# A change to a kernel

A Trainium2 kernel in raw Bass. Each change is traced through the code before it is run; then its result is given, and at the end why.

## The inputs

From the reference program:

~~~python
kernel_name = 'mk_seq_preln_d2_jaxref_r8_9f075a'
~~~

The reference program's inputs, by name, type and shape:

~~~text
L0_attn_x: float32 [1, 1024, 512]
L0_attn_Wqkv: float32 [512, 384]
L0_attn_bqkv: float32 [384]
L0_attn_Wo: float32 [128, 512]
L0_attn_bo: float32 [512]
L0_ffn_w1: float32 [1792, 512]
L0_ffn_mean_w1: float32 [1792, 512]
L0_ffn_w2: float32 [512, 1792]
L0_ffn_mean_w2: float32 [512, 1792]
L0_ffn_w3: float32 [1792, 512]
L0_ffn_mean_w3: float32 [1792, 512]
L1_attn_q_a_w: float32 [512, 192]
L1_attn_q_a_norm_w: float32 [192]
L1_attn_q_b_w: float32 [192, 6144]
L1_attn_kv_a_w: float32 [512, 128]
L1_attn_kv_a_norm_w: float32 [64]
L1_attn_kv_b_w: float32 [64, 8192]
L1_attn_o_w: float32 [4096, 512]
L1_attn_idx_wq_w: float32 [512, 2048]
L1_attn_idx_wk_w: float32 [512, 128]
L1_attn_idx_weights_w: float32 [512, 16]
L1_ffn_lora_A: float32 [8, 16, 512]
L1_ffn_lora_B: float32 [8, 512, 16]
L1_ffn_W: float32 [512, 512]
L1_ffn_bias: float32 [512]
L1_ffn_lora_weights: float32 [8]
~~~

## The kernel

This version passes the check below. Parts that the changes do not touch are left out, as marked.

~~~python
from contextlib import ExitStack
import numpy as np
import concourse.bass as bass
from concourse import mybir
F32 = mybir.dt.float32
F32R = mybir.dt.float32r
BF16 = mybir.dt.bfloat16
I8 = mybir.dt.int8
ALU = mybir.AluOpType
ACT = mybir.ActivationFunctionType
AXX = mybir.AxisListType.X
P = 128
S = 1024
HID = 512
NT = S // P
NK = HID // P
D0 = 128
INTER = 1792
NI = INTER // P
HEADS, NOPE, ROPE, VD = 32, 128, 64, 128
QKD = NOPE + ROPE
QR, KR = 192, 64
IDXH, IDXD, TOPK = 16, 128, 128
PAIRS = HEADS // 2
LATW = QR + KR + ROPE + IDXH
LORA_N, LORA_R, LORA_SCALE = 8, 16, 2.0
EPS = 1e-5
BIG = 1.0e30
FUTURE = -3.0e38
TAKEN = -3.3e38
LIFT, SHRINK = 3.2e38, 1.0e-8
WCHUNKS = 2 * NI + 16
RING = []
for _c in range(WCHUNKS):
    _slot = _c % 4
    _users = [_n for _n in range(_c) if RING[_n][0] == _slot]
    RING.append((_slot, _users[-1] if _users else None, len(_users)))
DOWN_CHUNKS = {0: 2, 1: 3, 2: 3, 3: 3, 4: 3, 5: 2}
W2_FROM = NI // 2
TRI = [P * (t * (t + 1) // 2) for t in range(NT + 1)]
# ... lines 41 to 46 stand in the diff
              "P8 F0 F1 P9 F2 F3 P10 P11 M0 P12 L0 M1 P13 L1 M2 P14 L2 P15 M3 L3".split()]
TAIL_ACT = {8: "F0 F1", 9: "F2 F3", 11: "E0 E1", 12: "R0 E2", 13: "R1 E3", 14: "R2"}
LAT_AT = 9
def ds(start, size):
    return bass.ds(start, size)
def items(order):
    return [(step[0], int(step[1:])) for step in order.split()]
ATT_PE = items("S0 S1 V0 V1 V2 V3 Z0 S2 V4 V5 V6 V7 T0 S3 T1 S4 T2 S5 T3 S6 O0 T4 S7 Y0 Y1 T5 Y2 T6 Y3 T7 O1 "
               "Y4 Y5 Y6 Y7")
ATT_ACT = items("C1 S0 S1 C2 V0 C1 S2 C2 V1 T0 C1 T1 S3 C1 T2 S4 C1 T3 S5 C2 S6 C2 O0 T4 C1 S7 C1 T5 C2 T6 C2 T7 O1")
ATT_DVE = items("S0 S1 V0 B0 S2 V1 T0 S3 T1 S4 T2 S5 T3 S6 O0 T4 S7 Y0 Y1 T5 Y2 T6 Y3 T7 O1 Y4 Y5 Y6 Y7")
FIRST_CHUNKS = {3: 4, 7: 2}
ADD_AT = {16: 0, 20: 4}
PE_ORDER = """T9 Q0+ S11 T10 V0 S12 T11 Q1+ T12 S13 T13 V1 T14 S14 T15 S15 T16 T17 V2 S0+ T18 T19 S1+ Q2+ T20 T21 S2+ S3+
    T22 T23 Q3+ S4+ T0+ V3 T1+ T2+ S5+ S6+ T3+ S7+ Y0 Y1 T4+ T5+ Y2 S8+ S9+ T6+ T7+ Y3 S10+ T8+"""
DVE_ORDER = """C4 S10 T8 Q0+ T9 T10 S11 T11 V0 S12 T12 C5 S13 Q1+ C6 T13 V1 T14 S14 T15 S15 T16 T17 C7 S0+ T18 T19 S1+ V2
    T20 T21 S2+ C0+ S3+ T22 T23 Q2+ C1+ T0+ Q3+ S4+ V3 T1+ S5+ S6+ C2+ S7+ T2+ T3+ C3+ Y0 T4+ Y1 T5+ Y2 S8+ T6+
    T7+ S9+ Y3"""
ACT_ORDER = """T10 T11 V0 T12 R0+ S11 S12 S13 T13 V1 T14 T15 S14 T16 T17 S15 T18 V2 T19 R1+ T20 T21 S0+ S1+ T22 W0 T23 S2+
    S3+ T0+ V3 T1+ R2+ W1 S4+ S5+ T2+ S6+ T3+ S7+ T4+ R3+ T5+ T6+ S8+ T7+ S9+ T8+ S10+ T9+"""
POOL_ORDER = """S8 S9 G0+ S10 S11 S12 R0+ G1+ S13 S14 S15 R1+ S0+ S1+ W0 S2+ G2+ S3+ W1 G3+ S4+ S5+ R2+ S6+ R3+ S7+"""
LAST_PE = """T9 S11 T10 V0 S12 T11 T12 S13 T13 V1 T14 S14 T15 S15 T16 T17 V2 T18 T19 A0 T20 A1 T21 A3 T22 T23 A2
    B0 B1 B2 B3 V3"""
# ... lines 70 to 74 left out
    for step in order.split():
# ... lines 76 to 94 left out
def build(nc, x_in, wqkv, bqkv, wo, bo, w1, m1, w2, m2, w3, m3, qa, qan, qb, kva, kvan, kvb, ow,
          iwq, iwk, iww, lA, lB, lW, lbias, lcoef, cos_q, sin_q, cos_k, sin_k, out,
          wq_d, wuvo_d, wfin_d):
    ctx = ExitStack()
    with ctx:
        def sem(name):
            return ctx.enter_context(nc.semaphore(name))
        def sbin(scope, name, shape, dt=F32):
            return scope.enter_context(nc.sbuf_tensor(name, shape, dt))
        def sb(name, shape, dt=F32):
            return sbin(ctx, name, shape, dt)
        x = sb("x", [P, NT * HID])
# ... lines 107 to 118 left out
        row_bc = sb("row_bc", [P, HID])
        n_scope = ExitStack()
        xn_t = sbin(n_scope, "xn_t", [P, 2, HID])
        n_scope.close()
        oT = sb("oT", [P, 2, HID], F32R)
# ... lines 124 to 126 left out
        w_scope = ExitStack()
        base = [sbin(w_scope, f"base{m}", [P, NI * 512]) for m in range(2)]
        q_scope = ExitStack()
        attn_raw = sbin(q_scope, "attn_raw", [P, NK * 3 * D0 + HID])
        bo_bc = sbin(q_scope, "bo_bc", [P, HID])
# ... lines 132 to 136 left out
        q_scope.close()
# ... lines 138 to 141 left out
        a_scope = ExitStack()
# ... lines 143 to 147 left out
        wo_h = sbin(a_scope, "wo_h", [P, HID], F32R)
        wo_l = sbin(a_scope, "wo_l", [P, HID], F32R)
# ... lines 150 to 152 left out
        a_scope.close()
        f_scope = ExitStack()
# ... lines 155 to 161 left out
        f_scope.close()
        xn1 = p0[:, 0:2, :].rearrange("p a s -> p (a s)").rearrange("p (t n) -> p t n", t=4)
        weff2 = (weff[:, 2, :], p0[:, 2, 0:512])
        w_scope.close()
        l_scope = ExitStack()
# ... lines 167 to 172 left out
        i_scope = ExitStack()
        iw = sbin(i_scope, "iw", [P, NT, IDXH])
# ... lines 175 to 184 left out
        t_scope = ExitStack()
        wlat_h = sbin(t_scope, "wlat_h", [P, NK, LATW], F32R)
        wlat_l = sbin(t_scope, "wlat_l", [P, NK, LATW], F32R)
        wlat_raw = sbin(t_scope, "wlat_raw", [P, NK, LATW])
        lat = sbin(t_scope, "lat", [P, NT, LATW])
        latn = sbin(t_scope, "latn", [P, NT, 384])
        lat_sq = sbin(t_scope, "lat_sq", [P, NT, QR])
        norm_bc = sbin(t_scope, "norm_bc", [P, QR + KR])
        cosk = sbin(t_scope, "cosk", [P, NT, ROPE // 2])
        sink = sbin(t_scope, "sink", [P, NT, ROPE // 2])
        rope_t = sbin(t_scope, "rope_t", [P, 2, NT, ROPE // 2])
        t_scope.close()
        r_scope = ExitStack()
        qb_raw = sbin(r_scope, "qb_raw", [P, 2, 2, 2 * QKD])
        kvb_raw = sbin(r_scope, "kvb_raw", [KR, 2, 512])
        ow_raw = (sbin(r_scope, "ow_raw", [P, 2, HID])[:], xn_t[:])
        qbT = sbin(r_scope, "qbT", [P, 2, QR])
        kvbT = sbin(r_scope, "kvbT", [P, 4, KR])
        pr_out = sbin(r_scope, "pr_out", [P, 2, 512 + HID])
        pr_hl = sbin(r_scope, "pr_hl", [P, 2, 512 + HID], F32R)
        lA_sb = sbin(r_scope, "lA_sb", [P, HID])
        lB_sb = sbin(r_scope, "lB_sb", [P, NK, P])
        lBT = sbin(r_scope, "lBT", [P, HID])
# ... lines 208 to 215 stand in the diff
        i_scope.close()
        h_scope = ExitStack()
        wq_h = sbin(h_scope, "wq_h", [P, 2, 2, 256], F32R)
        wq_l = sbin(h_scope, "wq_l", [P, 2, 2, 256], F32R)
        rop = sbin(h_scope, "rop", [P, 2, 2, 512])
        qc_h0 = sbin(h_scope, "qc_h0", [P, 2, S], F32R)
        qc_l0 = sbin(h_scope, "qc_l0", [P, 2, S], F32R)
        wuvo_h = sbin(h_scope, "wuvo_h", [P, 2, HID], F32R)
        wuvo_l = sbin(h_scope, "wuvo_l", [P, 2, HID], F32R)
        qc_h = [qc_h0, sbin(h_scope, "qc_h1", [P, 2, S], F32R)]
        qc_l = [qc_l0, sbin(h_scope, "qc_l1", [P, 2, S], F32R)]
        pm = sbin(h_scope, "pm", [P, 4, S])
        smx = sbin(h_scope, "smx", [P, 48])
        pTa_h = sbin(h_scope, "pTa_h", [P, 4, 512], F32R)
        pTa_l = sbin(h_scope, "pTa_l", [P, 4, 512], F32R)
        ol_f = sbin(h_scope, "ol_f", [P, 2, 512])
        ol_h = sbin(h_scope, "ol_h", [P, 2, S], F32R)
        ol_l = sbin(h_scope, "ol_l", [P, 2, S], F32R)
        wfin_h, wfin_l = (t[:].rearrange("p a s -> p (a s)").rearrange("p (k n) -> p k n", k=NK)
                          for t in (qc_h[0], qc_l[0]))
        h_scope.close()
        l_scope.close()
        def sems(prefix, names):
            return [sem(prefix + n) for n in names.split()]
        ld_a, ld_l, ld_e = sems("ld_", "a l e")
        ld_x = sems("ld_x", "0 1")
        ix_slot = sems("ix_", "ld0 ld1 ld2")
        ld_w = sems("ld_w", "0 1 2 3")
        consts, phase, st_out = sem("consts"), sem("phase"), sem("st_out")
        ln_xn, ln_tr, ln_hi, ln_lo = sems("ln_", "xn tr hi lo")
        rs_v, rs_s = sems("rs_", "v s")
        at_rv, at_rs, at_w, at_proj, at_q, at_qkv, at_vhi, at_v, at_b = sems("at_", "rv rs w proj q qkv vhi v b")
        at_wo, at_bv, at_z, at_zb = sems("at_", "wo bv z zb")
        at_s, at_max, at_exp, at_tr, at_hi, at_lo = sems("at_", "s max exp tr hi lo")
        at_o, at_ohi, at_ot, at_y, at_x = sems("at_", "o ohi ot y x")
        wt_d, wt_abs, wt_tot = sems("wt_", "d abs tot")
        ff_we, ff_tr, ff_hi, ff_lo = sems("ff_", "we tr hi lo")
        ff_we2, ff_tr2, ff_w2 = sems("ff_", "we2 tr2 w2")
        ff_gate, ff_up, ff_silu, ff_mul = sems("ff_", "gate up silu mul")
        fd_whi, fd_w, fd_hhi, fd_h, fd_mm, ff_y, ff_x = sems("fd_", "whi w hhi h mm y x")
        lt_ld, lt_w, lt_mm, lt_ev, lt_norm, lt_tr, lt_hi, lt_lo = sems("lt_", "ld w mm ev norm tr hi lo")
# ... lines 257 to 262 stand in the diff
        pr_st = sems("pr_st", "0 1")
        pr_pe = sem("pr_pe")
        hd_ldq, hd_ldu = sems("hd_ldq", "0 1"), sems("hd_ldu", "0 1")
        hd_go, hd_wz, hd_q, hd_ev, hd_mc, hd_rc, hd_rot, hd_qhi, hd_qlo = sems("hd_", "go wz q ev mc rc rot qhi qlo")
        hd_s, hd_max, hd_exp, hd_rec, hd_p, hd_tr, hd_hi, hd_lo = sems("hd_", "s max exp rec p tr hi lo")
        hd_o, hd_ocp, hd_of, hd_ohi, hd_olo, hd_y, hd_x = sems("hd_", "o ocp of ohi olo y x")
        en_ld, en_tb, en_bt, en_mm, en_f, en_hi, en_lo, en_st = sems("en_", "ld tb bt mm f hi lo st")
        en_rs, hd_last, en_bias, en_y, en_o, en_c = sems("en_", "rs last bias y o c")
        block = ctx.enter_context(nc.Block())
        def reach(e, signal, count):
            if count > 0:
                e.wait_ge(signal, count)
        def meet(e, n):
            e.drain().then_inc(phase, 1)
            e.wait_ge(phase, 5 * n)
        def f(ap):
            return ap.bitcast(F32)
        def mm3(pe, dst, lh, ll, rh, rl, start, stop):
            pe.matmul(dst, lh, rl, start=start, stop=False)
            pe.matmul(dst, ll, rh, start=False, stop=False)
            return pe.matmul(dst, lh, rh, start=False, stop=stop)
        def tile(t):
            return slice(t * P, (t + 1) * P)
        def xt(t):
            return x[:, t * HID:(t + 1) * HID]
# ... lines 288 to 290 left out
        def index_tiles(step):
            phase, head = divmod(step, IDXH)
            tiles = INDEX_TILES[phase]
            first = IDXH * sum(map(len, INDEX_TILES[:phase])) + head * len(tiles)
# ... lines 295 to 297 left out
        def score(n, t):
            return two_banks(score_bank(n), (t + 1) * P)
        def slot_free(n):
            return n - 3 if n < 48 else max(48, n - 1)
        def acc_of(t):
            return acc[:, TRI[t] - P:TRI[t + 1] - P]
# ... lines 304 to 327 left out
        def _(sp):
# ... lines 329 to 335 left out
            sp.dma_start(bo_bc[:], row(bo, HID)).then_inc(ld_a, 16)
            pairs = ((w1, m1), (w3, m3), (w2, m2))
            for chunk in range(WCHUNKS):
# ... lines 339 to 344 left out
                else:
                    c = slice((s % 4) * 448, (s % 4) * 448 + 448)
# ... lines 347 to 357 left out
            for a, w, src in ((0, QR, qa), (QR, KR + ROPE, kva), (QR + KR + ROPE, IDXH, iww)):
# ... lines 359 to 361 left out
            def load_index(step):
# ... lines 363 to 366 left out
                sp.dma_start(iwq_raw[:, step % 3],
                             iwq.rearrange("(k p) n -> p k n", p=P)[:, :, ds(step % IDXH * IDXD, IDXD)])\
# ... lines 369 to 387 left out
            def load_final(part):
                if part < NK:
                    sp.dma_start(lB_sb[:, part, :].rearrange("p (n r) -> p n r", n=LORA_N),
                                 lB[:, tile(part), :].rearrange("n p r -> p n r")).then_inc(en_ld, 16)
                elif part < NK + LORA_N:
                    n = part - NK
                    sp.dma_start(lc_col[n * LORA_R:(n + 1) * LORA_R, :], row(lcoef[n:n + 1], 1, LORA_R)).then_inc(en_ld, 16)
                elif part == NK + LORA_N:
                    sp.dma_start(lA_sb[:], lA.rearrange("n r d -> (n r) d")).then_inc(en_ld, 16)
                elif part == NK + LORA_N + 1:
                    sp.dma_start(lW_sb[:], lW.rearrange("(k p) n -> p k n", p=P)).then_inc(en_ld, 16)
            def store_pair(j):
                sp.wait_ge(pr_sp, j + 1)
                part = f(pr_buf[j % 2])
                sp.dma_start(wq_d[:, 0:P, ds(j * 256, 256)].rearrange("m p n -> p m n"), part[:, :, 0:256])\
                    .then_inc(pr_st[j % 2], 16)
                sp.dma_start(wq_d[:, P:QR, ds(j * 256, 256)].rearrange("m p n -> p m n"),
                             part[0:QR - P, :, 256:512]).then_inc(pr_st[j % 2], 16)
                sp.dma_start(wuvo_d[:, ds(j * P, P), :].rearrange("m p n -> p m n"), part[:, :, 512:1024])\
                    .then_inc(pr_st[j % 2], 16)
            def load_wq(pair):
                cols, slot = ds(pair * 256, 256), pair % 2
                for m, dst in enumerate((wq_h, wq_l)):
                    sp.dma_start(f(dst[:, slot, 0, :]), wq_d[m, 0:P, cols]).then_inc(hd_ldq[slot], 16)
                    sp.dma_start(f(dst[0:KR, slot, 1, :]), wq_d[m, P:QR, cols]).then_inc(hd_ldq[slot], 16)
                sp.dma_start(f(wq_h[KR:P, slot, 1, :]), wq_d[0, P:QR, cols]).then_inc(hd_ldq[slot], 16)
            def load_wuvo(pair):
                for m, dst in enumerate((wuvo_h, wuvo_l)):
                    sp.dma_start(f(dst[:, pair % 2, :]), wuvo_d[m, ds(pair * P, P), :]).then_inc(hd_ldu[pair % 2], 16)
            for step in range(2, STEPS + 8):
                if step < STEPS:
                    load_index(step)
                if step == 19:
                    sp.wait_ge(lt_lo, NT)
                    load_pair(0)
                    load_pair(1)
                if step - 4 in PAIR_AT:
                    load_pair(PAIR_AT[step - 4] + 2)
                if step - 8 in PAIR_AT:
                    store_pair(PAIR_AT[step - 8])
                if step >= 24:
                    load_final(step - 24)
            for m in range(2):
                sp.wait_ge(pr_st[m], 48)
            sp.wait_ge(ix_acc, 7 * IDXH)
            load_wq(0)
            load_wq(1)
            for j in range(LATER, PAIRS):
                if j + 2 < PAIRS:
                    load_pair(j + 2)
                if j > LATER:
                    store_pair(j - 1)
                if j == LATER + 2:
                    sp.wait_ge(en_lo, NK)
                    for m, src in enumerate((wfin_h, wfin_l)):
                        sp.dma_start(wfin_d[m], f(src).rearrange("p k n -> p (k n)")).then_inc(en_st, 16)
            store_pair(PAIRS - 1)
            sp.wait_ge(tk_mask, 5)
            load_wuvo(0)
            for m in range(2):
                sp.wait_ge(pr_st[m], 48 * PAIRS // 2)
            sp.wait_ge(en_st, 32)
            sp.drain().then_inc(hd_go, 1)
            for pair in range(1, PAIRS):
                if pair + 1 < PAIRS:
                    sp.wait_ge(hd_q, 4 * pair)
                    load_wq(pair + 1)
                if pair >= 2:
                    sp.wait_ge(hd_y, 4 * pair)
                load_wuvo(pair)
            sp.wait_ge(hd_s, 16 * (PAIRS - 1))
            for m, dst in enumerate((wfin_h, wfin_l)):
                sp.dma_start(f(dst).rearrange("p k n -> p (k n)"), wfin_d[m]).then_inc(ld_e, 16)
            sp.dma_start(row_bc[:], row(lbias, HID)).then_inc(ld_e, 16)
# ... lines 462 to 466 left out
        def _(pool):
# ... lines 468 to 482 left out
            def output_weights():
                pool.tensor_copy(wo_h[:], attn_raw[:, NK * 3 * D0:])
                pool.tensor_scalar(bv_f[:], ones[:], bq_col[:, 2:3], 0.0, ALU.mult, ALU.add)
# ... lines 486 to 490 left out
            def bias_rows(first):
                pool.wait_ge(at_zb, 1)
                for t in range(first, first + 4):
                    pool.tensor_tensor(xt(t), xt(t), bo_bc[:], ALU.add)
# ... lines 495 to 501 left out
                    output_weights()
                if chunk in ADD_AT:
                    bias_rows(ADD_AT[chunk])
                pool.wait_ge(ld_w[RING[chunk][0]], 32 * (RING[chunk][2] + 1))
                pool.tensor_tensor(slot, slot, base[m][:, s * width:(s + 1) * width], ALU.subtract).then_inc(wt_d, 1)
            pool.wait_ge(lt_ld, 48)
            pool.tensor_copy(wlat_h[:], wlat_raw[:])
            pool.drain()
            pool.tensor_tensor(wlat_l[:], wlat_raw[:], f(wlat_h[:]), ALU.subtract).then_inc(lt_w, 1)
            pool.wait_ge(ik_ld, 16)
            pool.tensor_copy(iwq_h[:, 1], iwq_raw[:, 2])
            pool.drain()
            pool.tensor_tensor(iwq_l[:, 1], iwq_raw[:, 2], f(iwq_h[:, 1]), ALU.subtract).then_inc(ik_w, 1)
            pool.memset(mbias[:, 0:P], 0.0)
            pool.drain()
            pool.affine_select(out=mbias[:, 0:P], in_=mbias[:, 0:P], compare_op=ALU.is_ge, fill=BIG, base=0,
                               pattern=[[-1, P]], channel_multiplier=1).then_inc(ix_mask, 1)
            def index_weights_lo(step):
                pool.wait_ge(ix_wh, step + 1)
                pool.tensor_tensor(iwq_l[:, step % 2], iwq_raw[:, step % 3], f(iwq_h[:, step % 2]),
                                   ALU.subtract).then_inc(ix_w, 1)
            def drop_later(phase):
                pool.wait_ge(ix_acc, (48, 80, 112)[phase])
                for t in INDEX_TILES[phase]:
# ... lines 526 to 531 stand in the diff
                pool.tensor_tensor(iqT_l[:, step % 2, 0:hi - lo], iq_f[:, step % 2, 0:hi - lo],
                                   f(iqT_h[:, step % 2, 0:hi - lo]), ALU.subtract).then_inc(ix_qlo, 1)
            def lat_rotate(o):
                kp = lat[:, :, QR + KR:QR + KR + ROPE].rearrange("p t (i two) -> p t i two", two=2)
                kt = latn[:, :, 256:384].rearrange("p t (a b c) -> p t a b c", a=2, b=2)
                pool.tensor_tensor(rope_t[:, 0], kp[:, :, :, o], cosk[:], ALU.mult)
                pool.tensor_tensor(rope_t[:, 1], kp[:, :, :, 1 - o], sink[:], ALU.mult)
                pool.drain()
                pool.tensor_tensor(kt[:, :, o, 0, :], rope_t[:, 0], rope_t[:, 1], ALU.add if o else ALU.subtract)\
                    .then_inc(lt_rot, 1)
                pool.drain()
            def lat_values():
                lv = latn[:, :, 256:384].rearrange("p t (a b c) -> p t a b c", a=2, b=2)[:, :, :, 1, :]
                vt = v3[:].rearrange("p t (m a c) -> p t m a c", m=3, a=2)
                pool.wait_ge(lt_norm, 1)
                pool.tensor_copy(vt[:, :, 0], lv)
                pool.tensor_copy(vt[:, :, 2], lv)
                pool.drain()
                pool.tensor_tensor(vt[:, :, 1], lv, f(vt[:, :, 0]), ALU.subtract).then_inc(lt_v, 1)
            def topk_mask(phase):
                for k, t in enumerate(INDEX_TILES[phase]):
                    pool.wait_ge(tk_rep, (45, 78)[phase] + k + 1)
                    pool.tensor_scalar(mbias[:, TRI[t]:TRI[t + 1]], acc_of(t), TAKEN, BIG, ALU.is_gt, ALU.mult)\
                        .then_inc(tk_mask, 1)
# ... lines 556 to 558 left out
                    .then_inc(pr_sp, 1)
            for step in range(3):
                index_weights_lo(step)
            index_lo(0)
            for step in range(STEPS):
                if step + 1 < STEPS:
                    index_lo(step + 1)
                if step + 3 < STEPS:
                    index_weights_lo(step + 3)
                if step in (IDXH, 2 * IDXH):
                    drop_later(step // IDXH - 1)
                if step == 1:
                    pool.wait_ge(lt_ev, NT)
                    pool.wait_ge(ld_l, 16 * 6)
                    lat_rotate(0)
                elif step == 3:
                    lat_rotate(1)
                elif step == 10:
                    lat_values()
                elif step == 18:
                    pool.wait_ge(lt_lo, NT)
                    pool.memset(pr_out[:], 0.0).then_inc(pr_z, 1)
                elif step == 33:
# ... lines 582 to 587 stand in the diff
            pool.wait_ge(hd_wz, 1)
            topk_mask(1)
            def rotate_add(p, i):
                pool.wait_ge(hd_rc, 4 * p + i + 1)
                pool.tensor_tensor(rop[:, i % 2, 0, :], rop[:, i % 2, 0, :], rop[:, i % 2, 1, :], ALU.add)\
                    .then_inc(hd_rot, 1)
            def rotate_lo(p, i):
                h, n = divmod(i, 2)
                c = slice(512 * n, 512 * n + 512)
                pool.wait_ge(hd_qhi, 4 * p + i + 1)
                pool.tensor_tensor(qc_l[p % 2][:, h, c], rop[:, i % 2, 0, :], f(qc_h[p % 2][:, h, c]),
                                   ALU.subtract).then_inc(hd_qlo, 1)
            for kind, i in TAIL_ORDER:
                if kind == "P":
                    split_pair(i)
                elif kind == "F":
                    pool.wait_ge(en_hi, i + 1)
                    pool.tensor_tensor(wfin_l[:, i, :], wf[i % 2], f(wfin_h[:, i, :]), ALU.subtract).then_inc(en_lo, 1)
                elif kind == "M":
                    c = slice(512 * (i % 2), 512 * (i % 2) + 512)
                    pool.wait_ge(hd_ev, i + 1)
                    pool.tensor_tensor(rop[:, i % 2, 0, :], rop[:, i % 2, 0, :], cosq[:, c], ALU.mult).then_inc(hd_mc, 1)
                    pool.tensor_tensor(rop[:, i % 2, 1, :], rop[:, i % 2, 1, :], sinq[:, c], ALU.mult).then_inc(hd_rc, 1)
# ... lines 611 to 616 left out
            def sum_lo(p, i):
                c = slice(512 * i, 512 * i + 512)
# ... lines 619 to 621 left out
            def head_period(period):
                for kind, i, p in steps(LAST_POOL if period == PAIRS - 1 else POOL_ORDER, period):
                    if kind == "S":
                        w = (i % NT + 1) * P
                        pool.wait_ge(hd_rec, 8 * p + i // 2 + 1)
                        pool.tensor_scalar(pm[:, i % 4, 0:w], pm[:, i % 4, 0:w], smx[:, 32 + i:33 + i], 0.0,
                                           ALU.mult, ALU.add).then_inc(hd_p, 1)
# ... lines 629 to 636 left out
            def last_scale(t):
                pool.wait_ge(en_rs, 1)
                pool.wait_ge(ln_tr, NT * 3 + t - 1)
                pool.tensor_scalar(norm_buf(3, t), xt(t), mv[:, t, 0:1], rs_out[:, t:t + 1],
                                   ALU.subtract, ALU.mult).then_inc(ln_xn, 1)
            def last_bias(t):
                pool.wait_ge(ln_xn, NT * 3 + t + 1)
                pool.tensor_tensor(xt(t), xt(t), row_bc[:], ALU.add).then_inc(en_bias, 1)
# ... lines 645 to 653 left out
        def _(act):
            COPY = ACT.Copy
            def sqrt(k, n, first=0):
                c = slice(first, first + n)
# ... lines 658 to 673 left out
            for half in range(2):
                act.wait_ge(at_rv, half + 1)
                c = slice(4 * half, 4 * half + 4)
# ... lines 677 to 762 left out
                reach(act, ix_q, step - 1)
                act.activation(iwq_h[:, step % 2], iwq_raw[:, step % 3], COPY).then_inc(ix_wh, 1)
            for step in NORM_EVICT.split():
                t = int(step[1:] or 0)
                if step[0] == "T":
                    act.wait_ge(ln_tr, NT * 2 + t + 1)
                    act.activation(xn_h[:, :, tile(t)], ps[:, t % 2, :].rearrange("p (k s) -> p k s", k=NK),
                                   COPY).then_inc(ln_hi, 1)
                elif step[0] == "L":
                    act.wait_ge(lt_mm, t + 1)
                    act.activation(lat[:, t, :], ps[:, 2 + t % 4, 0:LATW], COPY).then_inc(lt_ev, 1)
                elif step == "R":
                    sqrt(4, 4, 4)
            index_weights_hi(0)
            for b in range(2):
                act.wait_ge(ik_mm, b + 1)
                act.activation(ikT_h[:, b * 512:(b + 1) * 512], ps[:, b, :], COPY).then_inc(ik_hi, 1)
            def lat_hi(t):
                act.wait_ge(lt_tr, t + 1)
                act.activation(latT_h[:, :, tile(t)], ps[:, 6 + t % 2, 0:3 * P].rearrange("p (k s) -> p k s", k=3),
                               COPY).then_inc(lt_hi, 1)
            def index_hi(step):
                lo, hi = INDEX_COLS[step // IDXH]
                act.wait_ge(ix_q, step + 1)
# ... lines 787 to 795 stand in the diff
                reach(act, pr_mm, j)
                act.activation(kvbT[:].rearrange("p a n -> p (a n)"), ps[:, bank, 0:4 * KR], COPY).then_inc(pr_tev, 1)
                act.wait_ge(pr_t, 2 * j + 2)
                act.activation(qbT[:].rearrange("p a n -> p (a n)"), ps[:, bank + 1, 0:2 * QR], COPY).then_inc(pr_tev, 1)
                reach(act, pr_sp, j - 1)
                for k, parts in ((0, P), (1, QR - P)):
                    rot = qb_raw[0:parts, j % 2, k, :].rearrange("p (h r) -> p h r", h=2)[:, :, NOPE:QKD]\
                        .rearrange("p h (c two) -> p h two c", two=2)
                    last = act.activation(wq_view(j, k, parts)[:, :, :, 0, :], rot, COPY)
                last.then_inc(pr_pe, 1)
            def pair_evict(j):
                act.wait_ge(pr_mm, j + 1)
                for k, parts in ((0, P), (1, QR - P)):
                    src = ps[0:parts, pair_bank(j), 256 + P * k:256 + P * k + P]
                    act.activation(wq_view(j, k, parts)[:, :, :, 1, :],
                                   src.rearrange("p (h two c) -> p h two c", h=2, two=2), COPY,
                                   scale=-float(QKD) ** -0.5)
                act.activation(pr_out[:, j % 2, 512:1024], ps[:, pair_bank(j) + 1, :], COPY).then_inc(pr_out_w, 1)
            def pair_hi(j):
                act.wait_ge(pr_out_w, j + 1)
                reach(act, pr_st[j % 2], 48 * (j // 2))
                act.activation(pr_buf[j % 2][:, 0, :], pr_out[:, j % 2, :], COPY).then_inc(pr_ev, 1)
            index_weights_hi(1)
# ... lines 819 to 824 left out
                    index_weights_hi(step + 3)
                if LAT_AT <= step < LAT_AT + NT:
                    lat_hi(step - LAT_AT)
                if step - 1 in PAIR_AT:
                    pair_evict(PAIR_AT[step - 1])
                if step in PAIR_AT:
                    if PAIR_AT[step] == 0:
                        act.wait_ge(pr_z, 1)
                    pair_transposed(PAIR_AT[step])
                index_relu(step)
                if step == 3:
                    sqrt(5, 16)
                if step - 1 in PAIR_AT:
                    pair_hi(PAIR_AT[step - 1])
            def rotate_hi(p, i):
                h, n = divmod(i, 2)
                act.wait_ge(hd_rot, 4 * p + i + 1)
                act.activation(qc_h[p % 2][:, h, 512 * n:512 * n + 512], rop[:, i % 2, 0, :],
                               COPY).then_inc(hd_qhi, 1)
            def rotate_evict(i):
                reach(act, hd_qlo, i - 1)
                act.wait_ge(hd_q, i + 1)
                act.activation(rop[:, i % 2, 0, :], ps[:, i, :], COPY)
# ... lines 848 to 853 stand in the diff
                act.activation(wfin_h[:, k, :], ps[:, FINAL_BANKS[k], :], COPY).then_inc(en_hi, 1)
            act.wait_ge(en_ld, 16 * (2 + NK + LORA_N))
            act.activation(lc2_col[:], lc_col[:], COPY, scale=LORA_SCALE).then_inc(en_c, 1)
            pair_transposed(LATER)
            act.wait_ge(en_tb, 1)
            act.wait_ge(en_c, 1)
            act.activation(lBT[:], ps[:, 0, :], ACT.Identity, scale=lc2_col[:]).then_inc(en_bt, 1)
            for j in range(LATER, PAIRS):
                if j + 1 < PAIRS:
                    pair_transposed(j + 1)
                pair_evict(j)
                pair_hi(j)
                for step in TAIL_ACT.get(j, "").split():
                    i = int(step[1:])
                    if step[0] == "F":
                        final_evict(i)
                    elif step[0] == "E":
                        rotate_evict(i)
                    else:
                        if i == 0:
                            act.wait_ge(en_st, 32)
                        rotate_hi(0, i)
            for k, t in enumerate(INDEX_TILES[2]):
                act.wait_ge(tk_rep, 110 + k + 1)
                act.activation(mbias[:, TRI[t]:TRI[t + 1]], acc_of(t), ACT.Relu, bias=shift[:], scale=SHRINK)\
                    .then_inc(tk_last, 1)
            rotate_hi(0, 3)
            def sum_half(p, i):
                h, b = divmod(i, 2)
                mine, other = slice(KR * h, KR * h + KR), slice(KR * (1 - h), KR * (1 - h) + KR)
# ... lines 884 to 925 left out
        def _(dve):
# ... lines 927 to 932 left out
            def root(n, first):
                c = slice(first, first + n)
# ... lines 935 to 937 left out
                dve.tensor_tensor(q, r, r, ALU.mult)
                dve.drain()
                dve.tensor_tensor(q, q, v, ALU.mult)
                dve.drain()
                dve.tensor_scalar(q, q, -0.5, 1.5, ALU.mult, ALU.add)
                dve.drain()
                dve.tensor_tensor(r, r, q, ALU.mult)
# ... lines 945 to 949 left out
            def norm_stats(l, k):
# ... lines 951 to 953 left out
                dve.tensor_scalar(rs_var[:, 0:NT], mv[:, :, 1], EPS, None, ALU.add)
# ... lines 955 to 959 left out
            def norm_scale(l, t):
                if t >= (4 if l == 1 else 2):
                    dve.wait_ge(ln_tr, NT * l + t - (3 if l == 1 else 1))
                dve.tensor_scalar(norm_buf(l, t), xt(t), mv[:, t, 0:1], rs_out[:, t:t + 1],
                                  ALU.subtract, ALU.mult).then_inc(ln_xn, 1)
            def half_norm(k, first, n=4):
# ... lines 966 to 969 left out
                dve.tensor_scalar(rs_var[:, first:first + n], mv[:, first:first + n, 1], EPS, None, ALU.add)
                rsqrt(k, n, first)
            def first_norm(half):
                c = slice(4 * half, 4 * half + 4)
# ... lines 974 to 980 left out
                dve.tensor_scalar(rs_var[:, c], mv[:, c, 1], EPS, None, ALU.add)
# ... lines 982 to 994 left out
            for u in range(4):
                m, n = divmod(u, 2)
                c = slice(512 * n, 512 * n + 512)
                dve.wait_ge(at_q, u + 1)
                dve.scalar_tensor_tensor(qkT_l[:, m, c], ps[:, u, :], bq_col[:, m:m + 1], f(qkT_h[:, m, c]),
                                         ALU.add, ALU.subtract).then_inc(at_qkv, 1)
# ... lines 1001 to 1004 left out
            def means(m, a, b):
                dve.tensor_reduce(coef[:, m:m + 1], ps[:, 7, a:b], AXX, ALU.add)
                dve.drain()
                dve.tensor_scalar(coef[:, m:m + 1], coef[:, m:m + 1], 1.0 / (INTER * HID), None, ALU.mult)
                dve.drain()
            def effective(s, k):
                dve.scalar_tensor_tensor(weff[:, k, :], sgn[k][:, ds(s * 512, 512)], coef[:, k:k + 1],
                                         base[k][:, ds(s * 512, 512)], ALU.mult, ALU.add).then_inc(ff_we, 1)
            def effective_down(s):
                reach(dve, ff_tr2, s - 1)
                sg, bs, dst = (a.rearrange("p (c n) -> p c n", c=NK) for a in (sgn[2][:], base[2][:], weff2[s % 2]))
                dve.scalar_tensor_tensor(dst, sg[:, :, ds(s * P, P)], coef[:, 2:3], bs[:, :, ds(s * P, P)],
                                         ALU.mult, ALU.add).then_inc(ff_we2, 1)
# ... lines 1018 to 1024 left out
            for kind, i in ATT_DVE:
# ... lines 1026 to 1028 left out
                if kind == "B":
                    dve.wait_ge(at_z, 1)
                    dve.tensor_tensor(bo_bc[:], bo_bc[:], ps[:, 5, :], ALU.add).then_inc(at_zb, 1)
# ... lines 1032 to 1043 left out
                if kind == "S":
# ... lines 1045 to 1047 left out
                    dve.tensor_scalar(sm0[:, NT + i:NT + i + 1], sm0[:, i:i + 1], -float(D0) ** -0.5, None, ALU.mult)\
                        .then_inc(at_max, 1)
                elif kind == "T":
                    for c in range(2):
                        dve.wait_ge(at_hi, 2 * i + c + 1)
                        dst = (slice(None), slice(4 * c, 4 * c + 4), tile(i % 4))
# ... lines 1054 to 1063 left out
                else:
                    dve.wait_ge(at_b, i // 4 + 1)
                    dve.wait_ge(at_y, i + 1)
                    dve.scalar_tensor_tensor(xt(i), ps[:, 7 - i % 2, :], sm0[:, 3 * NT + i:3 * NT + i + 1], xt(i),
                                             ALU.mult, ALU.add).then_inc(at_x, 1)
# ... lines 1069 to 1080 left out
            def gate_mul(g, half):
                dve.wait_ge(ff_silu, 2 * g + half + 1)
                dve.wait_ge(ff_up, 2 * g + half + 1)
                dve.tensor_tensor(h_chunk(g, half), ps[:, 2 + half, :], xn_t[:, half, :], ALU.mult).then_inc(ff_mul, 1)
            def down_lo(g):
# ... lines 1086 to 1089 left out
                for half in range(2):
                    c = slice(512 * half, 512 * half + 512)
# ... lines 1092 to 1111 left out
            def down_add(i):
                dve.wait_ge(ff_y, i + 1)
                dve.tensor_tensor(xt(i), xt(i), ps[:, i, :], ALU.add).then_inc(ff_x, 1)
# ... lines 1115 to 1143 left out
            for b in range(2):
                c = slice(512 * b, 512 * b + 512)
# ... lines 1146 to 1148 left out
            dve.tensor_scalar(iw[:], lat[:, :, QR + KR + ROPE:LATW], float(IDXH) ** -0.5 * float(IDXD) ** -0.5, None,
                              ALU.mult)
# ... lines 1151 to 1153 left out
            def lat_squares(a, w):
                dve.tensor_tensor(lat_sq[:, :, 0:w], lat[:, :, a:a + w], lat[:, :, a:a + w], ALU.mult)
                dve.drain()
            def lat_means(c, w):
                dve.tensor_reduce(rs_var[:, NT * c:NT * c + NT], lat_sq[:, :, 0:w], AXX, ALU.add)
                dve.drain()
                dve.tensor_scalar(rs_var[:, NT * c:NT * c + NT], rs_var[:, NT * c:NT * c + NT], 1.0 / w, EPS,
                                  ALU.mult, ALU.add)
            def lat_scale(t):
                dve.scalar_tensor_tensor(latn[:, t, 0:QR], lat[:, t, 0:QR], rs_out[:, t:t + 1], norm_bc[:, 0:QR],
                                         ALU.mult, ALU.mult)
                dve.scalar_tensor_tensor(lv[:, t], lat[:, t, QR:QR + KR].rearrange("p (a c) -> p a c", a=2),
                                         rs_out[:, NT + t:NT + t + 1],
                                         norm_bc[:, QR:QR + KR].rearrange("p (a c) -> p a c", a=2),
                                         ALU.mult, ALU.mult)
# ... lines 1169 to 1173 left out
                elif step == 2:
                    lat_squares(QR, KR)
                    lat_means(1, KR)
                    dve.drain().then_inc(rs_v, 1)
                elif step == 4:
                    newton(5, 16)
                    dve.wait_ge(ld_l, 16 * 6)
                elif step in (5, 6):
                    for t in range(4 * (step - 5), 4 * (step - 5) + 4):
                        lat_scale(t)
                elif step == 7:
                    dve.drain()
                    dve.tensor_copy(latn[:, :, QR:256], latn[:, :, P:QR]).then_inc(lt_norm, 1)
                elif LAT_AT <= step < LAT_AT + NT:
                    t = step - LAT_AT
                    src = ps[:, 6 + t % 2, :]
                    dve.wait_ge(lt_hi, t + 1)
                    dve.tensor_tensor(latT_l[:, :, tile(t)],
                                      src[:, 0:3 * P].rearrange("p (k s) -> p k s", k=3)[:, 0:3:2, :],
                                      f(latT_h[:, 0:3:2, tile(t)]), ALU.subtract)
                    dve.tensor_tensor(latT_h[KR:P, 1, tile(t)], src[KR:P, P:2 * P],
                                      f(latT_h[KR:P, 1, tile(t)]), ALU.subtract).then_inc(lt_lo, 1)
            def index_sum(step):
# ... lines 1197 to 1214 stand in the diff
                    dve.max(top8[:, k, :], acc_of(t)).then_inc(tk_max, 1)
                for k, (n, t) in enumerate(tiles):
                    dve.wait_ge(tk_max, n + 1)
                    dve.match_replace(acc_of(t), top8[:, k, :], acc_of(t), TAKEN).then_inc(tk_rep, 1)
            def rotate(p, i):
                c, bank = slice(512 * (i % 2), 512 * (i % 2) + 512), Q_BANKS[i]
                lo, hi = slice(0, KR), slice(KR, P)
                dve.wait_ge(hd_q, 4 * p + i + 1)
                reach(dve, hd_qlo, 4 * p + i - 1)
                dve.tensor_tensor(rop[:, i % 2, 0, :], ps[:, bank, :], cosq[:, c], ALU.mult)
                dve.tensor_tensor(rop[lo, i % 2, 1, :], ps[hi, bank, :], sinq[hi, c], ALU.mult)
                dve.tensor_tensor(rop[hi, i % 2, 1, :], ps[lo, bank, :], sinq[lo, c], ALU.mult).then_inc(hd_rc, 1)
            for step in range(STEPS):
                index_sum(step)
                lat_work(step)
                if step >= IDXH:
                    topk_round(step - IDXH)
            for step in range(2 * IDXH, STEPS):
                topk_round(step)
            dve.wait_ge(tk_mask, 5)
            dve.wait_ge(hd_go, 1)
            def output_add(i, bank):
                return dve.tensor_tensor(xt(i), xt(i), ps[:, bank, :], ALU.add).then_inc(hd_x, 1)
            def sum_add(p, i):
                h, b = divmod(i, 2)
                r = slice(KR * h, KR * h + KR)
                dve.wait_ge(hd_ocp, 4 * p + i + 1)
                dve.tensor_tensor(ol_f[r, b, :], ps[r, 6, :], ol_f[r, b, :], ALU.add).then_inc(hd_of, 1)
            def head_period(period):
                for kind, i, p in steps(LAST_DVE if period == PAIRS - 1 else DVE_ORDER, period):
                    if kind == "S":
# ... lines 1246 to 1251 left out
                        dve.tensor_tensor_reduce(out=pm[:, i % 4, 0:w], in0=two_banks(2 * (i % 2), w),
                                                 in1=mbias[:, TRI[t]:TRI[t + 1]], scale=1.0, scalar=3.0 * BIG,
                                                 op0=ALU.add, op1=ALU.min, accum_out=smx[:, i:i + 1])\
# ... lines 1255 to 1260 left out
                    elif kind == "P":
# ... lines 1262 to 1264 left out
                        dve.tensor_scalar(pm[:, i % 4, :], pm[:, i % 4, :], smx[:, 32 + i:33 + i], None, ALU.mult)\
                            .then_inc(hd_last, 1)
                    elif kind == "T":
                        tq, c, nk = GROUP[i]
                        dh, dl = (pTa_h[:], pTa_l[:]) if tq % NT < 4 else (pTx_h, pTx_l)
                        at = (slice(None), slice(4 * c, 4 * c + nk), tile(tq % 4))
# ... lines 1271 to 1288 left out
            def last_out(t):
                dve.wait_ge(en_bias, t + 1)
                dve.wait_ge(en_y, t + 1)
                dve.tensor_tensor(xt(t), xt(t), ps[:, OUT_BANKS[t], :], ALU.add).then_inc(en_o, 1)
# ... lines 1293 to 1328 left out
        def _(pe):
# ... lines 1330 to 1341 left out
            for u in range(4):
                m, n = divmod(u, 2)
                c = slice(512 * n, 512 * n + 512)
# ... lines 1345 to 1368 left out
            for kind, i in ATT_PE:
# ... lines 1370 to 1381 left out
                if kind == "S":
# ... lines 1383 to 1386 left out
                    for n in range(2):
                        c = slice(512 * n, 512 * n + 512)
# ... lines 1389 to 1422 left out
            def project(g, k, half, done):
                tokens = slice(512 * half, 512 * half + 512)
# ... lines 1425 to 1488 left out
            for b in range(2):
                c = slice(512 * b, 512 * b + 512)
# ... lines 1491 to 1494 left out
            def index_project(step):
                par, c = step % 2, slice(*INDEX_COLS[step // IDXH])
# ... lines 1497 to 1514 left out
            def index_scores(step):
                par, first = step % 2, INDEX_COLS[step // IDXH][0]
                pe.wait_ge(ix_qlo, step + 1)
                for n, t in index_tiles(step):
                    w = (t + 1) * P
                    q = slice(t * P - first, t * P - first + P)
                    if n < 4:
                        reach(pe, lt_ev, NT)
                    reach(pe, ix_acc, slot_free(n))
                    for b in range(1 if t < 4 else 2):
                        c = slice(512 * b, min(w, 512 * b + 512))
# ... lines 1526 to 1528 left out
            def pair_transposes(j):
# ... lines 1530 to 1532 left out
                if j == LATER + 1:
                    pe.wait_ge(ix_acc, 7 * IDXH)
# ... lines 1535 to 1542 left out
            def pair_products(j):
                bank = pair_bank(j)
                pe.wait_ge(pr_tev, 2 * j + 2)
                for h in range(2):
                    c = slice(256 + h * KR, 256 + (h + 1) * KR)
                    pe.matmul(ps[:, bank, c], qbT[:, h, 0:P], kvbT[:, 2 * h, :], start=True, stop=True)
                    c = slice(384 + h * KR, 384 + (h + 1) * KR)
# ... lines 1550 to 1568 left out
            def queries(p, i):
# ... lines 1570 to 1581 left out
                w, c, bank = slice(h * P, h * P + P), slice(512 * n, 512 * n + 512), Q_BANKS[i] if p else i
# ... lines 1583 to 1618 left out
            def head_period(period):
                for kind, i, p in steps(LAST_PE if period == PAIRS - 1 else PE_ORDER, period):
                    if kind == "S":
# ... lines 1622 to 1632 left out
                        for b in range(1 if t < 4 else 2):
                            c = slice(512 * b, min(w, 512 * b + 512))
# ... lines 1635 to 1652 left out
                    elif kind == "V":
# ... lines 1654 to 1666 left out
                        for k in range(nk):
                            q = slice(max(0, k - 4 * b) * P, 512)
# ... lines 1669 to 1747 left out
def kernel(**inputs):
# ... lines 1749 to 1756 left out
    args.append(nc.dram_tensor("out", (1, S, HID), F32, kind="ExternalOutput").ap())
    for name, shape in (("wq", (2, QR, PAIRS * 256)), ("wuvo", (2, PAIRS * P, HID)),
                        ("wfin", (2, P, NK * HID))):
# ... lines 1760 to 1762 left out
~~~

## The check

Each version is built for the chip and then run in the instruction-level simulator with its race detector on. The run must end, and the outputs must be finite and agree with the reference within bounds. A version can fail by a data race, a semaphore race, a deadlock, NaN or inf, wrong values, a read of memory that it has not written, or a refusal by the build. The simulator fills memory that was never written with NaN and refuses most reads of bytes that still belong to an earlier tile.

## Change 1, to the kernel above

~~~diff
--- before.py
+++ after.py
@@ -41,6 +41,7 @@
 INDEX_TILES = ((1, 2, 3), (4, 5), (6, 7))
 INDEX_COLS = ((P, 512), (512, 768), (768, 1024))
 STEPS = 3 * IDXH
+SPLIT_TILE, SPLIT_COLS = NT - 1, 512
 PAIR_AT = {24: 0, 28: 1, 32: 2, 34: 3, 37: 4, 39: 5, 42: 6, 44: 7}
 LATER = len(PAIR_AT)
 TAIL_ORDER = [(_step[0], int(_step[1:])) for _step in
@@ -208,8 +209,11 @@
         lc_col = sbin(r_scope, "lc_col", [P, 1])
         lc2_col = sbin(r_scope, "lc2_col", [P, 1])
         lW_sb = sbin(r_scope, "lW_sb", [P, NK, HID])
+        pr_even = sbin(r_scope, "pr_even", [P, 2, 512 + HID], F32R)
+        g_scope = ExitStack()
+        gpart = sbin(g_scope, "gpart", [P, 2, SPLIT_COLS])
+        g_scope.close()
         wf0 = sbin(r_scope, "wf0", [P, HID])
-        pr_even = sbin(r_scope, "pr_even", [P, 2, 512 + HID], F32R)
         pr_buf = (pr_even[:], pr_hl[:])
         wf = (wf0[:], lB_sb[:].rearrange("p k n -> p (k n)"))
         r_scope.close()
@@ -257,6 +261,7 @@
         lt_rot, lt_v = sems("lt_", "rot v")
         ik_ld, ik_w, ik_mm, ik_hi, ik_lo = sems("ik_", "ld w mm hi lo")
         ix_wh, ix_w, ix_q, ix_qhi, ix_qlo, ix_s, ix_r, ix_acc, ix_mask = sems("ix_", "wh w q qhi qlo s r acc mask")
+        ix_gr, ix_gm, ix_ga = sems("ix_", "gr gm ga")
         tk_max, tk_rep, tk_mask, tk_last = sems("tk_", "max rep mask last")
         pr_t, pr_tev, pr_mm, pr_out_w, pr_ev, pr_z, pr_sp = sems("pr_", "t tev mm out ev z sp")
         pr_ldq, pr_ldo = sems("pr_ldq", "0 1"), sems("pr_ldo", "0 1")
@@ -526,6 +531,17 @@
                     d = acc[:, TRI[t] - P + t * P:TRI[t] + t * P]
                     pool.affine_select(out=d, in_=d, compare_op=ALU.is_ge, fill=FUTURE, base=0,
                                        pattern=[[-1, P]], channel_multiplier=1).then_inc(ix_mask, 1)
+            def part_sum(head):
+                part, total = gpart[:, head % 2, :], acc_of(SPLIT_TILE)[:, 0:SPLIT_COLS]
+                w = iw[:, SPLIT_TILE, head:head + 1]
+                pool.wait_ge(ix_gr, head + 1)
+                if head == 0:
+                    pool.tensor_scalar(total, part, w, 0.0, ALU.mult, ALU.add).then_inc(ix_ga, 1)
+                else:
+                    pool.tensor_scalar(part, part, w, 0.0, ALU.mult, ALU.add).then_inc(ix_gm, 1)
+                    pool.wait_ge(ix_gm, head)
+                    pool.wait_ge(ix_ga, head)
+                    pool.tensor_tensor(total, total, part, ALU.add).then_inc(ix_ga, 1)
             def index_lo(step):
                 lo, hi = INDEX_COLS[step // IDXH]
                 pool.wait_ge(ix_qhi, step + 1)
@@ -582,6 +598,9 @@
                     topk_mask(0)
                 if step - 2 in PAIR_AT:
                     split_pair(PAIR_AT[step - 2])
+                if step > 2 * IDXH:
+                    part_sum(step - 1 - 2 * IDXH)
+            part_sum(IDXH - 1)
             drop_later(2)
             pool.wait_ge(ix_mask, NT)
             pool.memset(f(wq_l[KR:P, :, 1, :]), 0.0).then_inc(hd_wz, 1)
@@ -787,9 +806,16 @@
                 act.activation(iq_f[:, step % 2, 0:hi - lo], ps[:, step % 2, 0:hi - lo], COPY)
                 act.activation(iqT_h[:, step % 2, 0:hi - lo], ps[:, step % 2, 0:hi - lo], COPY).then_inc(ix_qhi, 1)
             def index_relu(step):
+                head = step % IDXH
                 for n, t in index_tiles(step):
                     act.wait_ge(ix_s, n + 1)
-                    act.activation(score(n, t), score(n, t), ACT.Relu).then_inc(ix_r, 1)
+                    if t == SPLIT_TILE:
+                        reach(act, ix_ga, head - 1)
+                        act.activation(gpart[:, head % 2, :], score(n, t)[:, 0:SPLIT_COLS], ACT.Relu).then_inc(ix_gr, 1)
+                        part = score(n, t)[:, SPLIT_COLS:]
+                        act.activation(part, part, ACT.Relu).then_inc(ix_r, 1)
+                    else:
+                        act.activation(score(n, t), score(n, t), ACT.Relu).then_inc(ix_r, 1)
             def pair_transposed(j):
                 bank = pair_bank(j)
                 act.wait_ge(pr_t, 2 * j + 1)
@@ -848,6 +874,7 @@
                 act.activation(rop[0:KR, i % 2, 1, :], ps[KR:P, i, :], COPY)
                 act.activation(rop[KR:P, i % 2, 1, :], ps[0:KR, i, :], COPY).then_inc(hd_ev, 1)
             def final_evict(k):
+                act.wait_ge(ix_ga, IDXH)
                 act.wait_ge(en_mm, k + 1)
                 reach(act, en_lo, k - 1)
                 act.activation(wf[k % 2], ps[:, FINAL_BANKS[k], :], COPY).then_inc(en_f, 1)
@@ -1197,18 +1224,21 @@
                 head, tiles = step % IDXH, index_tiles(step)
                 for n, t in tiles:
                     w = iw[:, t, head:head + 1]
+                    c = slice(SPLIT_COLS if t == SPLIT_TILE else 0, (t + 1) * P)
                     dve.wait_ge(ix_r, n + 1)
                     if head == 0:
-                        dve.tensor_scalar(acc_of(t), score(n, t), w, None, ALU.mult).then_inc(ix_acc, 1)
+                        dve.tensor_scalar(acc_of(t)[:, c], score(n, t)[:, c], w, None, ALU.mult).then_inc(ix_acc, 1)
                     else:
                         dve.wait_ge(ix_acc, n - len(tiles) + 1)
-                        dve.scalar_tensor_tensor(acc_of(t), score(n, t), w, acc_of(t), ALU.mult, ALU.add)\
-                            .then_inc(ix_acc, 1)
+                        dve.scalar_tensor_tensor(acc_of(t)[:, c], score(n, t)[:, c], w, acc_of(t)[:, c],
+                                                 ALU.mult, ALU.add).then_inc(ix_acc, 1)
             def topk_round(step):
                 tiles = index_tiles(step)
                 for k, (n, t) in enumerate(tiles):
                     if step % IDXH == 0:
                         dve.wait_ge(ix_mask, t + 1)
+                        if t == SPLIT_TILE:
+                            dve.wait_ge(ix_ga, IDXH)
                         reach(dve, tk_rep, (0, 48, 80)[step // IDXH])
                     else:
                         dve.wait_ge(tk_rep, n - len(tiles) + 1)
~~~

### Trace

1. Hunks in order.
 - Constants: SPLIT_TILE = 7, SPLIT_COLS = 512.
 - r_scope: `pr_even` moves ahead of `wf0`. A new `gpart` [P, 2, 512] is taken and released in g_scope, so `wf0` begins at its address.
 - Semaphores ix_gr, ix_gm, ix_ga.
 - Pool: `part_sum(head)` reads `gpart` and `iw[:, 7, head]`, and writes `acc` of tile 7, columns 0:512. It is called at steps 33..47 for heads 0..14, then once for head 15.
 - ACT `index_relu`: tile 7's first 512 columns go to `gpart`, the rest stay in PSUM.
 - ACT `final_evict` waits ix_ga 16.
 - DVE `index_sum` and `topk_round`: tile 7 sums only columns 512:1024, and the top-k start waits ix_ga 16.

2. Counts of the new semaphores. Head 0: `ix_gr` reaches 1 and Pool writes `total`, giving ix_ga = 1. Head 1: ix_gm = 1, wait gm 1, wait ga 1, add, ga = 2. Head 8: gm reaches 8, ga 8 is met, then 9. Head 15: gm = 15, ga = 15, then 16. `ix_gm` is incremented at heads 1..15 only, which matches `wait_ge(ix_gm, head)`. Each semaphore has one incrementing engine, so no count can be met by a foreign increment.

3. Is a `gpart` slot overwritten too early? ACT at head h writes slot h%2 after `reach(act, ix_ga, head - 1)`. For h = 2 that is ga 1, head 0's sum. For h = 15 it is ga 14, heads 0..13, and slot 1 was last used by head 13. The ring is ordered by that line.

4. Can the new waits form a cycle? ACT's relu at step 34 (head 2) needs ga 1, from Pool step 33. Pool step 33 first runs `index_lo(34)`, `index_weights_lo(36)` and `topk_mask(0)`, the last needing tk_rep 48, from DVE's topk_round(15) at DVE step 31. A late trip: ACT step 47 needs ga 14, from Pool step 46, which also runs `split_pair(7)`; that depends on `pair_hi(7)` at ACT step 45, earlier in ACT's program. The ACT lines placing index_hi and index_weights_hi are partly left out, but the printed `index_weights_hi(step + 3)` runs ahead. No cycle shows.

5. PSUM. ACT reads score columns 0:512 in the activation carrying ix_gr, then rewrites 512:1024 and increments ix_r. ScalarE's queue is strict FIFO per the Trainium skill's PSUM page, and DVE waits `ix_r, n + 1`, touching only the second bank. PE reuses the score slot after ix_acc, which follows ix_r, which follows the first read on ACT. Pool reads SBUF only, so the ban on GpSimd touching PSUM is respected.

6. The accumulator. Pool writes tile 7 columns 0:512 and DVE 512:1024: disjoint. `drop_later(2)` masks tile 7 at local columns 896:1024, DVE's half, after ix_acc 112. `topk_round` reads the whole row after ix_mask 8 and ix_ga 16. Values: relu times weight, summed over 16 heads, is the same sum.

7. Where does `gpart` lie? Adding r_scope before it: 6144 + 4096 + 4096 + 1536 + 1024 + 8192 + 8192 + 3·2048 + two small columns + 8192 + 8192, about 55.8 KB. The sibling t_scope totals 3·5376 + 10752 + 12288 + 6144 + 1024 + 2·1024 + 2048 = 50,432 bytes, so `gpart` lies past it. It covers `wf0` plus 2048 bytes after it. `wf0`'s writer is `final_evict`, now behind `act.wait_ge(ix_ga, IDXH)`. Whether the extra 2 KB sits under an early-written h_scope buffer depends on i_scope lines 175-184, which are left out.

8. The read that moved engine is `iw`. Formerly only DVE read `iw[:, t, head]`, and ix_acc = 112 (48 + 32 + 32) said all those reads were finished. Now Pool also reads it: `w = iw[:, SPLIT_TILE, head:head + 1]`. What reuses iw's bytes?
 `iw` is the first tensor of i_scope: [P, 8, 16] fp32, 512 bytes per partition. After `i_scope.close()`, h_scope opens and its first tensor is `wq_h` [P, 2, 2, 256]. l_scope stays open under both, so `wq_h` starts at iw's address. `wq_h[:, 0, 0, :]` covers bytes 0..1023 on all 128 partitions, the whole of `iw`. Heads 14 and 15 of tile 7 are elements 126 and 127, bytes 504..511.

9. Who writes `wq_h` first, and behind which waits? SP: `sp.wait_ge(pr_st[m], 48)` for both m, `sp.wait_ge(ix_acc, 7 * IDXH)`, then `load_wq(0)`, whose first DMA writes `f(wq_h[:, 0, 0, :])`. `load_wq` holds no wait of its own, and the diff does not touch SP.
 What does ix_acc 112 imply for Pool? The last DVE sum waits ix_r 112, from ACT's relu at head 15, which waited ix_ga 14. So part_sum heads 0..13 are finished. Heads 14 and 15 are not covered.

10. Does another SP wait cover them? The last store before the load is `store_pair(7)` at SP step 52, waiting pr_sp 8. Pool raises that in `split_pair(7)` at Pool step 46, ahead of part_sum(13) in the same step. part_sum(14) comes at step 47 and part_sum(15) after the loop. The `load_final` DMAs carry no Pool wait. DVE's `wait_ge(ix_ga, IDXH)` sits in topk_round and SP does not wait on that round before `load_wq(0)`. Only `load_wuvo(0)` later waits tk_mask 5.
 So Pool's multiplications for heads 14 and 15 read `iw` while SP's DMA may write the same bytes, with nothing between. Head 15's read waits `ix_gr` 16, which is raised just before ix_r 112, so the two sides start from nearly the same event.

11. Remaining places. `pool.memset(f(wq_l[KR:P, :, 1, :]))` follows part_sum in Pool order. `wfin_h` and `rop` writes on ACT follow the F steps behind ix_ga 16. `tensor_scalar` with a [P, 1] scalar and 0.0 on Pool already appears in the passing code's form. The moved `pr_even` (about 47.6 to 55.8 KB) overlaps only t_scope's sink and rope_t, finished before `lt_lo` 8 and so before pair 0. Its neighbours in h_scope cannot be placed from the printed lines.

12. Weighing. Counts, slots, accumulator halves and PSUM all close. The finding in steps 8 to 10 is on every schedule in the ordering sense: the DMA into `wq_h` is guarded by a count that stopped covering all reads of `iw`. DMA latency may hide the wrong value in time, but a race detector judges ordering. The forecast is a data race on SBUF between Pool's read of `iw` and SP's load of `wq_h`; wrong values would be the second possibility.

Verdict before the run: it fails with a data race (chance of passing: 10 in 100).

### Result

The version failed with a data race.

~~~text
RaceCondition: Single-core race (core 0)
WRITE(wq_h) without proper synchronization with prior op READ(iw) which is Pool instruction #230, but this WRITE is only synchronized with Pool instructions through #229. The current op is SDMA packets on HWDGE queue of SP (qSPDynamicHW) engines 0,1,2,3,4,5,6,7,8,9,10,11,12,13,14,15 (#236 on engine 0).
Prior Instruction I-1117 :  PL TensorScalarPtr wait:S[ix_gr]>=15 out=[dt.float32@gpart_set:[[1024, 128], [1, 512]]] in=[dt.float32@gpart_set:[[1024, 128], [1, 512]], dt.float32@iw_set+126:[[128, 128], [1, 1]], 0] op0=AluOpType.mult reverse0=False op1=AluOpType.add reverse1=False apply_transpose=False is_tensor_scalar_addr=False is_scalar_tensor_tensor=False is_tensor_tensor_scan=False negate_second_output=False  update:S[ix_gm]++1
Current Instruction I-415 :  SP DMACopy wait:S[ix_acc]>=112 out=[dt.float32@wq_h_set:[[1024, 128], [1, 256]]] in=[dt.float32@wq_set:[[4096, 128], [1, 256]]] queue=qSPDynamicHW mode=Copy oob_is_err=True cce_op=AluOpType.bypass single_packet=False ant_dge_precooked=True  update:S[hd_ldq0]+=16
~~~

## Trying a fix

Steps 8 to 10 found it: Pool #230, waiting `ix_gr` 15, is head 14's multiplication by `iw` element 126; SP's first `wq_h` load waits only `ix_acc` 112. SP needs `ix_ga` 16, which also covers head 15.

~~~diff
--- before.py
+++ after.py
@@ -436,4 +436,5 @@
                 sp.wait_ge(pr_st[m], 48)
             sp.wait_ge(ix_acc, 7 * IDXH)
+            sp.wait_ge(ix_ga, IDXH)
             load_wq(0)
             load_wq(1)
~~~

Head 15's add raises `ix_ga` to 16 only after `ix_gm` 15, so every Pool read of `iw` precedes both `wq_h` loads. Pool reaches that add from stores and loads SP has already issued, so no cycle shows. The remaining risk is an overlap of `gpart` or the moved `pr_even` with h_scope buffers, whose offsets rest on left-out lines; the likely neighbours are written much later. Chance of passing: 88 in 100.

The patched version passed the check.

The run confirms the cure: the added wait puts Pool's last `iw` read before the first `wq_h` load in the simulator; the patched version was not run on a chip. The forecast's absence of a cycle rests partly on left-out lines, and the run shows no deadlock. The split of tile 7 stays whole. What is given up is overlap: SP's loads from `load_wq(0)` onward now follow Pool's last sum. By the printed lines `ix_ga` 16 is enough but not the least wait: head 15's multiplication, the last read of `iw`, already raises `ix_gm` to 15. The printed lines show no other place to mend.

## Why change 1 failed

The rule is the race detector's: a DMA's write must be synchronized with every earlier read of the same bytes by a compute engine. Before the change DVE was the printed reader of `iw` in the sums, and SP's wait for `7 * IDXH` counted all of those sums.

A chip is exposed too: the Trainium skill's architecture page says engines synchronize only through semaphores and calls unsynchronized access to one memory a real hazard.

The trace in hindsight. Steps 8 to 10 decided it and hold: the message bears out the shared address in step 8 and the limit of head 13 in step 9. Recounted: r_scope ahead of `gpart` is 55,808 bytes plus two small columns, t_scope is 50,432, and `split_pair(7)` falls in Pool step 46, before part_sum(14) in step 47.

Step 4's absence of a cycle and step 7's doubt about the 2048 bytes behind `wf0` rested partly on left-out lines. The patched version keeps that `gpart` and shows no deadlock or race in the simulator.

To carry over. When a change moves part of a computation to another engine, list each buffer the new engine reads, find what later overwrites those bytes, under the same name or another, and check that the waits before that write order it after the new engine's last read.
